# A change to a kernel

A Trainium2 kernel in Tile for eight cores. Each change is traced through the code before it is run; then its result is given, and at the end why.

## The inputs

From the reference program:

~~~python
kernel_name = 'mk_decoder_postln_d1_seqx_r4_4b40fe'
~~~

The reference program's inputs, by name, type and shape, before any split over the cores:

~~~text
x: bfloat16 [4, 1024, 256]
ctx_1024: bfloat16 [4, 64, 256]
L0_attn_Wq: bfloat16 [256, 256]
L0_attn_bq: bfloat16 [256]
L0_attn_Wk: bfloat16 [256, 256]
L0_attn_bk: bfloat16 [256]
L0_attn_Wv: bfloat16 [256, 256]
L0_attn_bv: bfloat16 [256]
L0_attn_Wo: bfloat16 [256, 256]
L0_attn_bo: bfloat16 [256]
L0_xattn_Wq: bfloat16 [256, 256]
L0_xattn_bq: bfloat16 [256]
L0_xattn_Wkv: bfloat16 [512, 256]
L0_xattn_bkv: bfloat16 [512]
L0_xattn_Wo: bfloat16 [256, 256]
L0_xattn_bo: bfloat16 [256]
L0_ffn_ln1_w: bfloat16 [256]
L0_ffn_ln1_b: bfloat16 [256]
L0_ffn_w_qkv: bfloat16 [256, 768]
L0_ffn_w_proj: bfloat16 [256, 256]
L0_ffn_ln2_w: bfloat16 [256]
L0_ffn_ln2_b: bfloat16 [256]
L0_ffn_gate_w: bfloat16 [256, 8]
L0_ffn_gate_b: bfloat16 [8]
L0_ffn_w1: bfloat16 [8, 256, 1024]
L0_ffn_w2: bfloat16 [8, 1024, 256]
~~~

## The kernel

This version passes the check below. Parts that the changes do not touch are left out, as marked.

~~~python
from contextlib import ExitStack
import numpy as np
import ml_dtypes
import concourse.bass as bass
from concourse import mybir
from concourse.libnrt import PhysicalAddress, get_dma_mask_from_physical, logical_to_physical_core_id
F32 = mybir.dt.float32
BF = mybir.dt.bfloat16
I32 = mybir.dt.int32
I16 = mybir.dt.int16
ALU = mybir.AluOpType
ACT = mybir.ActivationFunctionType
AX = mybir.AxisListType
ET = mybir.EngineType
PSUM = bass.MemoryType.PSUM
EPS = 1e-5
MAGIC = 1.5 * 2.0 ** 29
NS = 1024
BLK = 64
NBLK = 15
def input_shard_spec():
    b = (("core_a", "core_b"), None, None)
    return {
        "x": b,
        "ctx_1024": b,
        "L0_attn_Wq": (None, "hbm"),
        "L0_attn_Wk": (None, "hbm"),
        "L0_attn_bq": ("hbm",),
        "L0_attn_bk": ("hbm",),
    }
def dft_tables():
    s = np.arange(512)[:, None].astype(np.float64)
    g = np.arange(256)[None, :].astype(np.float64)
    w = 2 * np.pi / NS
    ev = np.concatenate([np.cos(w * 2 * g * s), np.sin(w * 2 * g * s)], axis=1)
    ev[:, 256] = (-1.0) ** np.arange(512)
    od = np.concatenate([np.cos(w * (2 * g + 1) * s), np.sin(w * (2 * g + 1) * s)], axis=1)
    evi = ev.T * (2.0 / NS)
    evi[0] *= 0.5
    evi[256] *= 0.5
    odi = od.T * (2.0 / NS)
    return [np.ascontiguousarray(t).astype(ml_dtypes.bfloat16) for t in (ev, od, evi, odi)]
def cap(t, off, dims):
    a = t[:]
    return bass.AP(tensor=a.tensor, offset=a.offset + off, ap=[tuple(a.ap[0])] + [tuple(d) for d in dims])
def pair_send(tc, cc, dst, slot, src_of):
    n = None
    for arm in tc.SwitchCoreId([ET.Pool], n=128):
        r = arm.logical % 8
        peer = logical_to_physical_core_id(arm.logical - r + (r ^ 1), arm.node_id_4, trn_type="TRN2")
        mask = get_dma_mask_from_physical(arm.pa.phys, peer)
        pa = PhysicalAddress.from_phys(peer)
        cc.remote_dma(dst, src_of(r), remote_sem=cc.sems[slot], pid=pa.pnc, routing_id=pa.rid, dma_engine_mask=mask)
        k = bin(mask).count("1")
        assert n in (None, k)
        n = k
    return n
def kernel(tc, ins, outs):
    nc = tc.nc
    out = outs[0]
    I = {k.replace("L0_", ""): v for k, v in ins.items()}
    x, ctx = I["x"], I["ctx_1024"]
    GROUP = [list(range(8))]
    PAIRS = [[0, 1], [2, 3], [4, 5], [6, 7]]
    def const(arr, name):
        return nc.inline_tensor(np.ascontiguousarray(arr), name=name)
    tE, tO, tEi, tOi = dft_tables()
# ... lines 68 to 75 left out
    fc = np.concatenate([
        (e8[None, :] <= e8[:, None]).astype(np.float32).reshape(-1),
        (8 - e8).astype(np.float32),
        np.tile(BLK * e8, (8, 1)).astype(np.float32).reshape(-1),
# ... lines 80 to 94 left out
    cst = es.enter_context(tc.tile_pool(name="cst", bufs=1))
    big = es.enter_context(tc.tile_pool(name="big", bufs=1))
    work = es.enter_context(tc.tile_pool(name="work", bufs=2))
    lnp = es.enter_context(tc.tile_pool(name="lnp", bufs=4))
    es1 = ExitStack()
    s1 = es1.enter_context(tc.tile_pool(name="s1", bufs=1))
    XN = s1.tile([128, 8, 256], BF, name="XN")
    nc.sync.dma_start(out=XN[:], in_=x[0].rearrange("(k p) c -> p k c", p=128))
    TE = s1.tile([128, 4, 512], BF, name="TE")
    nc.scalar.dma_start(out=TE[:], in_=cE[:, :].rearrange("(k p) f -> p k f", p=128))
    TO = s1.tile([128, 4, 512], BF, name="TO")
    nc.sync.dma_start(out=TO[:], in_=cO[:, :].rearrange("(k p) f -> p k f", p=128))
    WQK = cst.tile([128, 2, 256], BF, name="WQK")
    nc.scalar.dma_start(out=WQK[:, :, 0:128], in_=I["attn_Wq"][:, :].rearrange("(k p) f -> p k f", p=128))
    nc.scalar.dma_start(out=WQK[:, :, 128:256], in_=I["attn_Wk"][:, :].rearrange("(k p) f -> p k f", p=128))
    bqk = cst.tile([1, 256], BF, name="bqk")
    nc.scalar.dma_start(out=bqk[:, 0:128], in_=I["attn_bq"][None, :])
    nc.scalar.dma_start(out=bqk[:, 128:256], in_=I["attn_bk"][None, :])
    TEI = s1.tile([128, 4, 512], BF, name="TEI")
    nc.sync.dma_start(out=TEI[:], in_=cEi[:, :].rearrange("(k p) f -> p k f", p=128))
    TOI = s1.tile([128, 4, 512], BF, name="TOI")
    nc.sync.dma_start(out=TOI[:], in_=cOi[:, :].rearrange("(k p) f -> p k f", p=128))
    CB = cst.tile([128, 384], BF, name="CB")
    nc.sync.dma_start(out=CB[:], in_=c_bf[:, :])
    ident, Lst, BDm = CB[:, 0:128], CB[:, 128:256], CB[:, 256:384]
    CF = cst.tile([128, 402], F32, name="CF")
# ... lines 121 to 128 left out
    WV = s1.tile([128, 2, 2, 128], BF, name="WV")
    WO = s1.tile([128, 2, 256], BF, name="WO")
    rows = s1.tile([16, 128], BF, name="rows")
# ... lines 132 to 141 left out
    brow = cst.tile([1, 5, 256], BF, name="brow")
# ... lines 143 to 147 left out
    X16 = s1.tile([16, 256], BF, name="X16")
    nc.sync.dma_start(out=X16[:], in_=x[0, 0:16, :])
    CTX = s1.tile([64, 256], BF, name="CTX")
    nc.sync.dma_start(out=CTX[:], in_=ctx[0])
    XW = s1.tile([128, 2, 256], BF, name="XW")
    nc.sync.dma_start(out=XW[:], in_=I["xattn_Wq"][:, :].rearrange("(k p) c -> p k c", p=128))
    XKV = s1.tile([128, 4, 256], BF, name="XKV")
    nc.sync.dma_start(out=XKV[:], in_=I["xattn_Wkv"][:, :].rearrange("(k p) c -> p k c", p=128))
    XO = s1.tile([128, 2, 256], BF, name="XO")
    nc.sync.dma_start(out=XO[:], in_=I["xattn_Wo"][:, :].rearrange("(k p) c -> p k c", p=128))
    XR = cst.tile([128, 4, 256], BF, name="XR")
    for par in range(2):
# ... lines 160 to 163 left out
    WQKV = cst.tile([128, 2, 768], BF, name="WQKV")
    nc.sync.dma_start(out=WQKV[:], in_=I["ffn_w_qkv"][:, :].rearrange("(k p) c -> p k c", p=128))
    WP = cst.tile([128, 2, 256], BF, name="WP")
    nc.sync.dma_start(out=WP[:], in_=I["ffn_w_proj"][:, :].rearrange("(k p) c -> p k c", p=128))
    GW = cst.tile([128, 2, 8], BF, name="GW")
    nc.sync.dma_start(out=GW[:], in_=I["ffn_gate_w"][:, :].rearrange("(k p) c -> p k c", p=128))
    W1 = big.tile([128, 8, 2, 1024], BF, name="W1")
    W2 = big.tile([128, 8, 8, 256], BF, name="W2")
# ... lines 172 to 174 left out
    ones_r = cst.tile([1, 512], BF, name="ones_r")
    nc.vector.memset(ones_r[:], 1.0)
    ones_f = cst.tile([1, 128], F32, name="ones_f")
    nc.vector.memset(ones_f[:], 1.0)
    ones_b = cst.tile([128, 128], BF, name="ones_b")
    nc.gpsimd.memset(ones_b[:], 1.0)
    ones_bf32 = cst.tile([128, 128], F32, name="ones_bf32")
    nc.gpsimd.memset(ones_bf32[:], 1.0)
    dc = cst.tile([1, 128], BF, name="dc")
    nc.vector.memset(dc[:], 0.0)
    nc.vector.memset(dc[:, 0:1], float(NS))
    nhalf = cst.tile([128, 4], F32, name="nhalf")
    nc.gpsimd.memset(nhalf[:], -0.5)
    zero8 = cst.tile([128, 8], F32, name="zero8")
    nc.gpsimd.memset(zero8[:], 0.0)
    neg1 = cst.tile([128, 1], F32, name="neg1")
    nc.gpsimd.memset(neg1[:], -1.0)
    epsc = cst.tile([128, 2], F32, name="epsc")
    nc.gpsimd.memset(epsc[:, 0:1], EPS)
    nc.gpsimd.memset(epsc[:, 1:2], EPS * EPS)
    slot_i = cst.tile([128, NBLK * BLK], I16, name="slot_i")
    nc.gpsimd.iota(slot_i[:], pattern=[[1, NBLK * BLK]], base=0, channel_multiplier=0, allow_small_or_imprecise_dtypes=True)
    o_all = big.tile([128, 8, 4, 256], BF, name="o_all")
    sw_in = cst.tile([128, 512], BF, name="sw_in")
    xn_in = cst.tile([128, 2, 512], BF, name="xn_in")
    warm = cst.tile([128, 512], BF, name="warm")
    nc.vector.memset(warm[:], 0.0)
    U = s1.tile([128, 4, 256], BF, name="U")
    V = s1.tile([128, 4, 256], BF, name="V")
    nc.vector.tensor_tensor(out=U[:], in0=XN[:, 0:4, :], in1=XN[:, 4:8, :], op=ALU.add)
    nc.vector.tensor_tensor(out=V[:], in0=XN[:, 0:4, :], in1=XN[:, 4:8, :], op=ALU.subtract)
    sA = s1.tile([128, 1024], BF, name="sA")
    sB = s1.tile([128, 1024], BF, name="sB")
    with ExitStack() as st:
        p1 = st.enter_context(tc.tile_pool(name="p1", bufs=2, space=PSUM))
        wps = p1.tile([128, 512], F32, name="wps", bufs=1)
        for _ in range(10):
            nc.tensor.matmul(wps[:], lhsT=warm[:, 0:128], rhs=warm[:], start=True, stop=True)
        XF = [s1.tile([128, 2, 512], BF, name=f"XF{t}") for t in range(2)]
        for t, (src, tab) in enumerate(((U, TE), (V, TO))):
            for cc in range(2):
                ps = p1.tile([128, 512], F32, name="psx")
# ... lines 217 to 222 left out
        PF = []
        for t in range(2):
            q = p1.tile([128, 4, 256], F32, name="psq")
# ... lines 226 to 231 left out
            ks = s1.tile([128, 4, 128], F32, name="ks")
            nc.scalar.copy(out=ks[:], in_=q[:, :, 128:256])
            t12 = s1.tile([128, 4, 128], F32, name="t12")
            nc.vector.tensor_tensor(out=t12[:], in0=q[:, :, 0:128], in1=ks[:], op=ALU.mult)
            t3 = s1.tile([128, 2, 128], F32, name="t3")
            nc.vector.tensor_tensor(out=t3[:], in0=q[:, 2:4, 0:128], in1=ks[:, 0:2, :], op=ALU.mult)
            t4 = s1.tile([128, 2, 128], F32, name="t4")
            nc.vector.tensor_tensor(out=t4[:], in0=q[:, 0:2, 0:128], in1=ks[:, 2:4, :], op=ALU.mult)
            pf = work.tile([128, 4, 128], BF, name="pf")
# ... lines 241 to 246 left out
        for t, tab in enumerate((TEI, TOI)):
            ps = p1.tile([128, 512], F32, name="psx")
# ... lines 249 to 251 left out
        babs = s1.tile([128, 512], F32, name="babs")
        nc.scalar.activation(out=babs[:], in_=ab[1][:], func=ACT.Abs)
        hi = s1.tile([128, 512], F32, name="hi")
        nmx = work.tile([128, 1], F32, name="nmx")
        nc.vector.tensor_tensor_reduce(out=hi[:], in0=ab[0][:], in1=babs[:], scale=-1.0, scalar=3.0e38, op0=ALU.add, op1=ALU.min, accum_out=nmx[:])
        lo = s1.tile([128, 512], F32, name="lo")
        nc.vector.tensor_tensor(out=lo[:], in0=ab[0][:], in1=babs[:], op=ALU.subtract)
        sm = work.tile([128, 2], F32, name="sm")
        for q_, (src, sc) in enumerate(((hi, -1.0), (lo, 1.0))):
            nc.scalar.activation(out=cap(sA, 2 * q_, [(4, 256), (1, 2)]), in_=src[:].rearrange("p (a b) -> p a b", b=2), func=ACT.Exp, scale=sc, bias=nmx[:], accum_out=sm[:, q_:q_ + 1])
        rs = cst.tile([128, 1], F32, name="rs")
    cols = cst.tile([128, 16], F32, name="cols")
    Mw = cst.tile([128, 2, 256], BF, name="Mw")
    WqT = cst.tile([128, 2, 256], BF, name="WqT")
    WkvT = cst.tile([128, 2, 512], BF, name="WkvT")
    WoT = cst.tile([128, 2, 256], BF, name="WoT")
    KB = cst.tile([128, 2, 8, 64], BF, name="KB")
    VB = cst.tile([128, 8, 34], BF, name="VB")
    GWf = cst.tile([128, 2, 8], F32, name="GWf")
    gbf = cst.tile([1, 8], F32, name="gbf")
    colb = cst.tile([128, 2], BF, name="colb")
    qkb = cst.tile([128, 4], F32, name="qkb")
    bob = cst.tile([128, 256], F32, name="bob")
    bvp = cst.tile([1, 256], BF, name="bvp")
    GWs = cst.tile([128, 2, 8], F32, name="GWs")
    nc.gpsimd.tensor_copy(out=GWf[:], in_=GW[:])
    nc.gpsimd.tensor_copy(out=gbf[:], in_=brow[:, 3, 0:8])
    gbc = cst.tile([128, 8], F32, name="gbc")
    GH = cst.tile([128, 2, 16], BF, name="GH")
    with ExitStack() as st:
        pp = st.enter_context(tc.tile_pool(name="pp", bufs=1, space=PSUM))
        def tr(dst, src, parts):
            ps = pp.tile([128, 128], BF, name="ptr", bufs=2)
            n_ = src.shape[1]
            nc.tensor.transpose(ps[:n_, :parts], src, ident[:parts, :parts])
            nc.scalar.copy(out=dst, in_=ps[:n_, :parts])
        tr(cols[:, 0:16], rows[:, :], 16)
        nc.scalar.copy(out=colb[:], in_=cols[:, 8:10])
        pgb = pp.tile([128, 512], F32, name="pm", bufs=1)
# ... lines 291 to 297 left out
        gcs = work.tile([128, 8], F32, name="gcs")
        nc.scalar.mul(out=gcs[:], in_=pgb[:, 8:16], mul=1.0 / 256)
        for c in range(2):
            nc.gpsimd.tensor_tensor(out=GWs[:, c, :], in0=GWs[:, c, :], in1=gcs[:], op=ALU.subtract)
            nc.gpsimd.tensor_copy(out=GH[:, c, 0:8], in_=GWs[:, c, :])
            nc.gpsimd.tensor_tensor(out=GH[:, c, 8:16], in0=GWs[:, c, :], in1=GH[:, c, 0:8], op=ALU.subtract)
        nc.gpsimd.tensor_tensor(out=rs[:], in0=sm[:, 0:1], in1=sm[:, 1:2], op=ALU.add)
        nc.gpsimd.tensor_tensor(out=rs[:], in0=rs[:], in1=neg1[:], op=ALU.pow)
        pbo = pp.tile([128, 512], F32, name="pm", bufs=1)
        nc.tensor.matmul(pbo[:, 0:256], lhsT=ones_r[:, 0:128], rhs=brow[:, 2, :], start=True, stop=True)
        nc.scalar.copy(out=bob[:], in_=pbo[:, 0:256])
        xT16 = cst.tile([128, 2, 16], BF, name="xT16")
        for c in range(2):
            tr(xT16[:, c, :], X16[:, c * 128:(c + 1) * 128], 16)
        ctxT = cst.tile([128, 2, 2, 64], BF, name="ctxT")
# ... lines 313 to 320 left out
        for a in range(2):
            ps = pp.tile([128, 512], F32, name="pm", bufs=1)
            for c in range(2):
                nc.tensor.matmul(ps[:, 0:16], lhsT=WV[:, c, a, :], rhs=xT16[:, c, :], start=(c == 0), stop=(c == 1))
            vT = work.tile([128, 16], F32, name="vT")
            nc.scalar.activation(out=vT[:], in_=ps[:, 0:16], func=ACT.Identity, bias=cols[:, 4 + a:5 + a])
            bd = work.tile([128, 8, 16], BF, name="bd")
            nc.gpsimd.tensor_tensor(out=bd[:], in0=BDm.rearrange("p (h i) -> p h i", h=8), in1=vT[:, None, :].to_broadcast([128, 8, 16]), op=ALU.mult)
            ps2 = pp.tile([128, 512], F32, name="pm", bufs=1)
            nc.tensor.matmul(ps2[:, 0:256], lhsT=bd[:].rearrange("p h i -> p (h i)"), rhs=WO[:, a, :], start=True, stop=True)
            if a == 0:
                nc.scalar.mul(out=Mw[:, a, :], in_=ps2[:, 0:256], mul=rs[:, 0:1])
            else:
                nc.scalar.copy(out=Mw[:, a, :], in_=ps2[:, 0:256])
        for f in range(2):
            ps = pp.tile([128, 512], F32, name="pm", bufs=1)
            for c in range(2):
                nc.tensor.matmul(ps[:, 0:64], lhsT=WkvT[:, c, f * 128:(f + 1) * 128], rhs=ctxT[:, c, 0, :], start=(c == 0), stop=(c == 1))
            kT = work.tile([128, 64], BF, name="kT")
            nc.scalar.activation(out=kT[:], in_=ps[:, 0:64], func=ACT.Identity, bias=cols[:, 2 + f:3 + f])
            nc.gpsimd.tensor_scalar(out=kT[:], in0=kT[:], scalar1=0.25, scalar2=1.0, op0=ALU.mult, op1=ALU.mult)
            nc.gpsimd.tensor_tensor(out=KB[:, f], in0=kT[:, None, :].to_broadcast([128, 8, 64]), in1=BDm.rearrange("p (h i) -> p h i", h=8)[:, :, 0:1].to_broadcast([128, 8, 64]), op=ALU.mult)
        ps = pp.tile([128, 512], F32, name="pm", bufs=1)
        for c in range(2):
            nc.tensor.matmul(ps[:, 0:256], lhsT=ctxT[:, c].rearrange("p d k -> p (d k)"), rhs=WkvT[:, c, 256:512], start=(c == 0), stop=False)
        nc.tensor.matmul(ps[:, 0:256], lhsT=ones_r[:, 0:128], rhs=brow[:, 1, :], start=False, stop=True)
        nc.gpsimd.memset(VB[:], 0.0)
        nc.gpsimd.memset(VB[0:64, :, 16:17], 1.0)
# ... lines 349 to 352 left out
        psb = pp.tile([128, 16], F32, name="psb", bufs=1)
# ... lines 354 to 360 left out
        bvc = work.tile([128, 2], BF, name="bvc")
        nc.scalar.copy(out=bvc[:], in_=psb[:, 8:10])
        ps = pp.tile([128, 512], F32, name="pm", bufs=1)
# ... lines 364 to 366 left out
        for c in range(2):
            nc.gpsimd.tensor_scalar(out=WQKV[:, c, :], in0=WQKV[:, c, :], scalar1=cols[:, 6 + c:7 + c], scalar2=1.0, op0=ALU.mult, op1=ALU.mult)
    nc.gpsimd.memset(o_all[:], 0.0)
    cur, nxt = sA, sB
    def stage(o, i0, i1, omax, omin):
        nc.vector.tensor_tensor(out=cap(nxt, *omax), in0=cap(cur, *i0), in1=cap(cur, *i1), op=ALU.max)
        nc.vector.tensor_tensor(out=cap(nxt, *omin), in0=cap(cur, *i0), in1=cap(cur, *i1), op=ALU.min)
    def uniform(base, n, s):
        a = (base, [(2 * s, n // (2 * s)), (1, s)])
        b = (base + s, [(2 * s, n // (2 * s)), (1, s)])
        stage(None, a, b, a, b)
# ... lines 378 to 397 left out
    o0 = nxt[:, bass.ds(h_v * 512, 512)]
    nc.vector.tensor_tensor(out=o0, in0=cap(cur, *a), in1=cap(cur, *b), op=ALU.max)
    o1 = nxt[:, bass.ds(512 - h_v * 512, 512)]
    nc.vector.tensor_tensor(out=o1, in0=cap(cur, *a), in1=cap(cur, *b), op=ALU.min)
    cur, nxt = nxt, cur
    sends = None
    for base in (512, 0):
        c0, n0 = cur, nxt
        a = (base, [(2, 256)])
        b = (base + 1, [(2, 256)])
        nc.vector.tensor_tensor(out=cap(n0, *a), in0=cap(c0, *a), in1=cap(c0, *b), op=ALU.max)
        nc.vector.tensor_tensor(out=cap(n0, *b), in0=cap(c0, *a), in1=cap(c0, *b), op=ALU.min)
        c0, n0 = n0, c0
        for bit in range(7, -1, -1):
# ... lines 412 to 414 left out
            if bit == 0:
                n0 = cst.tile([128, 512], BF, name=f"srt{base}")
                oa = (0, a[1])
                ob = (s, b[1])
            else:
                oa, ob = a, b
            nc.vector.tensor_tensor(out=cap(n0, *oa), in0=cap(c0, *a), in1=cap(c0, *b), op=ALU.max)
            nc.vector.tensor_tensor(out=cap(n0, *ob), in0=cap(c0, *a), in1=cap(c0, *b), op=ALU.min)
            c0, n0 = n0, c0
        if base == 512:
            theirs = cst.tile([128, 512], BF, name="theirs")
            nc.scalar.mul(out=theirs[:], in_=c0[:], mul=rs[:, 0:1])
        else:
            mine = c0
    with tc.collective(replica_groups=GROUP, alternate_barrier_sems=True, shared_outs=[sw_in[:]], sems=1) as cc:
        n = pair_send(tc, cc, sw_in[:], 0, lambda r: theirs[:])
        cc.wait_inc(cc.sems[0], n, acquire=[sw_in[:]])
    es1.close()
    def ln_stats(src, twice=False):
        k = 2 if twice else 1
        b6 = lnp.tile([128, 6], F32, name="b6")
        nc.vector.bn_stats(out=b6[:], in_=src)
        mv = lnp.tile([128, 2], F32, name="mv")
        nc.vector.bn_aggr(out=mv[:], in_=b6[:])
        lnv = lnp.tile([128, 2], F32, name="lnv")
        nc.scalar.activation(out=lnv[:, 0:1], in_=mv[:, 1:2], func=ACT.Ln, bias=epsc[:, 0:1])
        if twice:
            nc.scalar.activation(out=lnv[:, 1:2], in_=mv[:, 1:2], func=ACT.Ln, scale=1.0 + EPS, bias=epsc[:, 1:2])
        rstd = lnp.tile([128, 2], F32, name="rstd")
        nc.scalar.activation(out=rstd[:, 0:k], in_=lnv[:, 0:k], func=ACT.Exp, scale=-0.5)
        return mv, rstd
    def ln_apply_act(dst, src, mv, rstd):
        nmr = lnp.tile([128, 1], F32, name="nmr")
        nc.vector.scalar_tensor_tensor(out=nmr[:], in0=mv[:, 0:1], scalar=-1.0, in1=rstd[:, 0:1], op0=ALU.mult, op1=ALU.mult)
        nc.scalar.activation(out=dst, in_=src, func=ACT.Identity, scale=rstd[:, 0:1], bias=nmr[:])
    def ln_apply(dst, src, mv, rstd, i=0):
        nc.vector.tensor_scalar(out=dst, in0=src, scalar1=mv[:, 0:1], scalar2=rstd[:, i:i + 1], op0=ALU.subtract, op1=ALU.mult)
    x2 = cst.tile([128, 4, 256], F32, name="x2")
    xnT = cst.tile([128, 2, 512], BF, name="xnT")
    es2 = ExitStack()
    s2 = es2.enter_context(tc.tile_pool(name="s2", bufs=1))
    x1 = s2.tile([128, 4, 256], F32, name="x1")
    x1T = s2.tile([128, 2, 512], BF, name="x1T")
    qT = s2.tile([128, 2, 512], BF, name="qT")
    T4 = range(4)
    def rows_of(i):
        return slice(i * 128, (i + 1) * 128)
    with ExitStack() as st:
        p2 = st.enter_context(tc.tile_pool(name="p2", bufs=4, space=PSUM))
        wk = st.enter_context(tc.tile_pool(name="wk", bufs=4))
        def bank(dt=F32):
            return p2.tile([128, 512 if dt == F32 else 1024], dt, name="bk")
        def heat(n, src=None):
            ps = bank()
            for _ in range(n):
                w_ = src.shape[-1]
                nc.tensor.matmul(ps[:, 0:w_], lhsT=warm[:, 0:128], rhs=src[:], start=True, stop=True)
        heat(5, theirs)
        po = [bank() for _ in T4]
        for i in T4:
            o = po[i][:, 0:256]
            nc.tensor.matmul(o, lhsT=ident, rhs=XR[:, i, :], start=True, stop=False)
            nc.tensor.matmul(o, lhsT=ones_r[:, 0:128], rhs=brow[:, 0, :], start=False, stop=False)
        for i in T4:
            nc.tensor.matmul(po[i][:, 0:256], lhsT=sw_in[:, rows_of(i)], rhs=Mw[:, 1, :], start=False, stop=False)
        for i in T4:
            nc.tensor.matmul(po[i][:, 0:256], lhsT=mine[:, rows_of(i)], rhs=Mw[:, 0, :], start=False, stop=True)
        x1b = []
        for i in T4:
            o = po[i][:, 0:256]
            mv, rstd = ln_stats(o)
            t = wk.tile([128, 256], BF, name="x1b")
            ln_apply(t[:], o, mv, rstd)
            x1b.append(t)
            ln_apply_act(x1[:, i, :], o, mv, rstd)
            nc.gpsimd.tensor_tensor(out=x1[:, i, :], in0=x1[:, i, :], in1=bob[:], op=ALU.add)
        for i in T4:
            pt = bank(BF)
            for c in range(2):
                nc.tensor.transpose(pt[:, c * 128:(c + 1) * 128], x1b[i][:, c * 128:(c + 1) * 128], ident)
            nc.scalar.copy(out=x1T[:, :, rows_of(i)], in_=pt[:, 0:256].rearrange("p (c t) -> p c t", c=2))
        for i in T4:
            ps = bank()
            for f in range(2):
                for c in range(2):
                    nc.tensor.matmul(ps[:, f * 128:(f + 1) * 128], lhsT=WqT[:, c, f * 128:(f + 1) * 128], rhs=x1T[:, c, rows_of(i)], start=(c == 0), stop=(c == 1))
            nc.scalar.activation(out=qT[:, 0, rows_of(i)], in_=ps[:, 0:128], func=ACT.Identity, bias=cols[:, 0:1])
            nc.vector.tensor_scalar(out=qT[:, 1, rows_of(i)], in0=ps[:, 128:256], scalar1=cols[:, 1:2], scalar2=None, op0=ALU.add)
        P = []
        for i in T4:
            pn = p2.tile([128, 2, 512], F32, name="pn", bufs=2)
            for f in range(2):
                nc.tensor.matmul(pn[:, f, :], lhsT=qT[:, f, rows_of(i)], rhs=KB[:, f].rearrange("p h k -> p (h k)"), start=True, stop=True)
            nm = wk.tile([128, 16, 1], F32, name="nm")
            sv = pn[:].rearrange("p f (h k) -> p (f h) k", k=64)
            nc.vector.tensor_reduce(out=nm[:], in_=sv, axis=AX.X, op=ALU.max)
            sd = wk.tile([128, 16, 64], F32, name="sd", bufs=2)
            nc.vector.tensor_tensor(out=sd[:], in0=sv, in1=nm[:].to_broadcast([128, 16, 64]), op=ALU.subtract)
            t = wk.tile([128, 1024], BF, name="P")
            nc.scalar.activation(out=t[:], in_=sd[:].rearrange("p h k -> p (h k)"), func=ACT.Exp)
            P.append(t)
        PT = []
        for i in T4:
            pt = bank(BF)
            for j in range(8):
                nc.tensor.transpose(pt[:, j * 128:(j + 1) * 128], P[i][:, j * 128:(j + 1) * 128], ident)
            t = wk.tile([128, 8, 128], BF, name="PT")
            nc.scalar.copy(out=t[:].rearrange("p j t -> p (j t)"), in_=pt[:])
            PT.append(t)
        yb = []
        for i in T4:
            py = bank()
            for j in range(8):
                nc.tensor.matmul(py[:, j * 34:(j + 1) * 34], lhsT=PT[i][:, j, :], rhs=VB[:, j, :], start=True, stop=True)
            pyv = py[:, 0:272].rearrange("p (j a) -> p j a", a=17)
            ri = wk.tile([128, 16, 1], F32, name="ri")
            nc.vector.reciprocal(out=ri[:], in_=pyv[:, :, 16:17])
            t = wk.tile([128, 256], BF, name="yb")
            nc.vector.tensor_tensor(out=t[:].rearrange("p (h d) -> p h d", h=16), in0=pyv[:, :, 0:16], in1=ri[:].to_broadcast([128, 16, 16]), op=ALU.mult)
            yb.append(t)
        yT = []
        for i in T4:
            pt = bank(BF)
            for c in range(2):
                nc.tensor.transpose(pt[:, c * 128:(c + 1) * 128], yb[i][:, c * 128:(c + 1) * 128], ident)
            t = wk.tile([128, 256], BF, name="yT")
            nc.scalar.copy(out=t[:], in_=pt[:, 0:256])
            yT.append(t)
        xh1 = []
        for i in T4:
# ... lines 545 to 548 left out
            z = wk.tile([128, 256], F32, name="z")
            nc.vector.tensor_tensor(out=z[:], in0=o, in1=x1[:, i, :], op=ALU.add)
            mv, rstd = ln_stats(z[:], twice=True)
            t = wk.tile([128, 256], BF, name="xh1")
            ln_apply(t[:], z[:], mv, rstd, 1)
            xh1.append(t)
            nmr = lnp.tile([128, 1], F32, name="nmr2")
            nc.gpsimd.tensor_scalar(out=nmr[:], in0=mv[:, 0:1], scalar1=rstd[:, 0:1], scalar2=-1.0, op0=ALU.mult, op1=ALU.mult)
            nc.gpsimd.tensor_scalar(out=x2[:, i, :], in0=z[:], scalar1=rstd[:, 0:1], scalar2=nmr[:], op0=ALU.mult, op1=ALU.add)
        for i in T4:
            heat(3, yT[3])
            pt = bank(BF)
            for c in range(2):
                nc.tensor.transpose(pt[:, c * 128:(c + 1) * 128], xh1[i][:, c * 128:(c + 1) * 128], ident)
            nc.scalar.copy(out=xnT[:, :, rows_of(i)], in_=pt[:, 0:256].rearrange("p (c t) -> p c t", c=2))
    es2.close()
    with tc.collective(replica_groups=GROUP, alternate_barrier_sems=True, shared_outs=[xn_in[:]], sems=1) as cc:
        n = pair_send(tc, cc, xn_in[:], 0, lambda r: xnT[:])
        cc.wait_inc(cc.sems[0], n, acquire=[xn_in[:]])
    s4 = es.enter_context(tc.tile_pool(name="s4", bufs=1))
    x3 = s4.tile([128, 4, 256], F32, name="x3")
    xh2b = s4.tile([128, 4, 256], BF, name="xh2b")
    of = s4.tile([128, 4, 256], BF, name="of")
    lg = s4.tile([128, 4, 8], F32, name="lg")
    es3 = ExitStack()
    s3 = es3.enter_context(tc.tile_pool(name="s3", bufs=1))
    QT = s3.tile([128, 2, 2, 512], BF, name="QT")
    KT = [s3.tile([128, 2, 512], BF, name=f"KT{s}") for s in range(2)]
    qbm = s3.tile([128, 2, 2], F32, name="qbm")
    for v in range(2):
        nc.gpsimd.tensor_tensor(out=qbm[:, v, :], in0=qkb[:, 0:2], in1=par_mask[:, v:v + 1].to_broadcast([128, 2]), op=ALU.mult)
    VV = [s3.tile([128, 4, 16, 17], BF, name=f"VV{s}") for s in range(2)]
    for s in range(2):
        nc.gpsimd.memset(VV[s][:, :, :, 16:17], 1.0)
    with ExitStack() as st:
        p4 = st.enter_context(tc.tile_pool(name="p4", bufs=1, space=PSUM))
        ptp = st.enter_context(tc.tile_pool(name="ptp", bufs=3))
        wk = st.enter_context(tc.tile_pool(name="wk3", bufs=2))
        def gbank(dt=F32):
            return p4.tile([128, 512 if dt == F32 else 1024], dt, name="gb", bufs=2)
        def q_proj(g, th):
            ps = gbank()
            tok = slice(th * 256, (th + 1) * 256)
            for c in range(2):
                nc.tensor.matmul(ps[:, 0:256], lhsT=WQKV[:, c, g * 128:(g + 1) * 128], rhs=xnT[:, c, tok], start=(c == 0), stop=(c == 1))
            nc.vector.tensor_scalar(out=QT[:, 0, g, tok], in0=ps[:, 0:256], scalar1=qkb[:, g:g + 1], scalar2=par_mask[:, 0:1], op0=ALU.add, op1=ALU.mult)
            if g == 0 and th == 0:
                nc.scalar.activation(out=QT[:, 1, g, tok], in_=ps[:, 0:256], func=ACT.Identity, scale=par_mask[:, 1:2], bias=qbm[:, 1, g:g + 1])
            else:
                nc.vector.tensor_scalar(out=QT[:, 1, g, tok], in0=ps[:, 0:256], scalar1=qkb[:, g:g + 1], scalar2=par_mask[:, 1:2], op0=ALU.add, op1=ALU.mult)
        def k_proj(s, src, g, lo_, n_, eng="dve"):
            ps = gbank()
            tok = slice(lo_, lo_ + n_)
            for c in range(2):
                nc.tensor.matmul(ps[:, 0:n_], lhsT=WQKV[:, c, 256 + g * 128:384 + g * 128], rhs=src[:, c, tok], start=(c == 0), stop=(c == 1))
            if eng == "act":
                nc.scalar.activation(out=KT[s][:, g, tok], in_=ps[:, 0:n_], func=ACT.Identity, bias=qkb[:, 2 + g:3 + g])
            else:
                nc.vector.tensor_scalar(out=KT[s][:, g, tok], in0=ps[:, 0:n_], scalar1=qkb[:, 2 + g:3 + g], scalar2=None, op0=ALU.add)
        def v_proj(s, src, i):
            ps = gbank()
            for c in range(2):
                nc.tensor.matmul(ps[:, 0:256], lhsT=src[:, c, i * 128:(i + 1) * 128], rhs=WQKV[:, c, 512:768], start=(c == 0), stop=(c == 1))
            nc.vector.tensor_copy(out=VV[s][:, i, :, 0:16], in_=ps[:, 0:256].rearrange("p (h d) -> p h d", h=16))
        def post(i, py):
            ri = wk.tile([128, 16, 1], F32, name="ri")
            nc.vector.reciprocal(out=ri[:], in_=py[:, :, 16:17])
            yb = wk.tile([128, 256], BF, name="yb")
            nc.vector.tensor_tensor(out=yb[:].rearrange("p (h d) -> p h d", h=16), in0=py[:, :, 0:16], in1=ri[:].to_broadcast([128, 16, 16]), op=ALU.mult)
            return yb
        G = {"yT": {}, "hl": {}, "rstd": {}}
        def steps(tiles, ybs):
            def flip(i):
                pt = gbank(BF)
                for c in range(2):
                    nc.tensor.transpose(pt[:, c * 128:(c + 1) * 128], ybs[i][:, c * 128:(c + 1) * 128], ident)
                G["yT"][i] = wk.tile([128, 256], BF, name="yT")
                nc.vector.tensor_copy(out=G["yT"][i][:], in_=pt[:, 0:256])
            def proj(i):
                ps = gbank()
                o = ps[:, 0:256]
                nc.tensor.matmul(o, lhsT=ones_r[:, 0:128], rhs=bvp[:], start=True, stop=False)
                for c in range(2):
                    nc.tensor.matmul(o, lhsT=G["yT"][i][:, c * 128:(c + 1) * 128], rhs=WP[:, c, :], start=False, stop=(c == 1))
                nc.vector.tensor_tensor(out=x3[:, i, :], in0=o, in1=x2[:, i, :], op=ALU.add)
                hl = wk.tile([128, 2, 256], BF, name="hl")
                nc.vector.tensor_copy(out=hl[:, 0, :], in_=x3[:, i, :])
                nc.vector.tensor_tensor(out=hl[:, 1, :], in0=x3[:, i, :], in1=hl[:, 0, :], op=ALU.subtract)
                G["hl"][i] = hl
                mv, rstd = ln_stats(x3[:, i, :])
                ln_apply(xh2b[:, i, :], x3[:, i, :], mv, rstd)
                nc.gpsimd.tensor_tensor(out=x3[:, i, :], in0=x3[:, i, :], in1=x2[:, i, :], op=ALU.add)
                G["rstd"][i] = rstd
            def gate(i):
                pt = gbank(BF)
                for t in range(2):
                    for c in range(2):
                        k = 2 * t + c
                        nc.tensor.transpose(pt[:, k * 128:(k + 1) * 128], G["hl"][i][:, t, c * 128:(c + 1) * 128], ident)
                xT = wk.tile([128, 2, 2, 128], BF, name="xT")
                nc.vector.tensor_copy(out=xT[:].rearrange("p t c n -> p (t c n)"), in_=pt[:, 0:512])
                plg = gbank()
                for c in range(2):
                    nc.tensor.matmul(plg[:, 0:16], lhsT=xT[:, 0, c, :], rhs=GH[:, c, :], start=(c == 0), stop=False, skip_group_check=True)
                for c in range(2):
                    nc.tensor.matmul(plg[:, 0:8], lhsT=xT[:, 1, c, :], rhs=GH[:, c, 0:8], start=False, stop=(c == 1), skip_group_check=True)
                la = wk.tile([128, 8], F32, name="la")
                nc.vector.scalar_tensor_tensor(out=la[:], in0=plg[:, 8:16], scalar=G["rstd"][i][:, 0:1], in1=gbc[:], op0=ALU.mult, op1=ALU.add)
                nc.vector.scalar_tensor_tensor(out=lg[:, i, :], in0=plg[:, 0:8], scalar=G["rstd"][i][:, 0:1], in1=la[:], op0=ALU.mult, op1=ALU.add)
            return [(lambda f=f, i=i: f(i)) for f in (flip, proj, gate) for i in tiles]
        units = [(qh, s, hp, kp) for qh in range(2) for s in range(2) for kp in range(2) for hp in range(8)]
        def heads_of(hp):
            return [8 * (hp // 4) + 2 * (2 * (hp % 2) + a) + (hp // 2) % 2 for a in range(2)]
        pys = {}
        sc = {}
        def scores(u):
            qh, s, hp, kp = units[u]
            g, par = hp // 4, (hp // 2) % 2
            ps = p4.tile([128, 2, 2, 256], F32, name="psc", bufs=2)
            for kk in range(2):
                kc = 2 * kp + kk
                for a in range(2):
                    r0 = 64 * (hp % 2) + 32 * a
                    nc.tensor.matmul(ps[:, a, kk, :], lhsT=KT[s][r0:r0 + 32, g, kc * 128:(kc + 1) * 128], rhs=QT[r0:r0 + 32, par, g, qh * 256:(qh + 1) * 256], start=True, stop=True)
            sc[u] = ps
        q_proj(0, 0)
        k_proj(0, xnT, 0, 0, 256, "act")
        scores(0)
        scores(1)
        v_proj(0, xnT, 0)
        v_proj(0, xnT, 1)
        q_proj(1, 0)
        k_proj(0, xnT, 1, 0, 256)
        k_proj(0, xnT, 0, 256, 256)
        k_proj(0, xnT, 1, 256, 256)
        v_proj(0, xnT, 2)
        v_proj(0, xnT, 3)
        later = [lambda: k_proj(1, xn_in, 0, 0, 512), lambda: k_proj(1, xn_in, 1, 0, 512)]
        later += [lambda i=i: v_proj(1, xn_in, i) for i in range(4)]
        later += [lambda g=g: q_proj(g, 1) for g in range(2)]
        ybs = {}
        early = []
        for u, (qh, s, hp, kp) in enumerate(units):
            if s == 0 and hp == 0 and kp == 0:
                for t in range(2):
                    pys[2 * qh + t] = p4.tile([128, 16, 17], F32, name=f"py{t}")
            pt = ptp.tile([128, 2, 2, 256], BF, name="pt4")
            nc.scalar.activation(out=pt[:], in_=sc.pop(u)[:], func=ACT.Exp, scale=0.25)
            if u + 2 < len(units):
                scores(u + 2)
            for a in range(2):
                hd = heads_of(hp)[a]
                for kk in range(2):
                    kc = 2 * kp + kk
                    for t in range(2):
                        nc.tensor.matmul(pys[2 * qh + t][:, hd, :], lhsT=pt[:, a, kk, t * 128:(t + 1) * 128], rhs=VV[s][:, kc, hd, :], start=(u % 32 == 0 and a == 0 and kk == 0), stop=(u % 32 == 31 and a == 1 and kk == 1), skip_group_check=True)
            if u >= 6 and later:
                later.pop(0)()
            if u in (31, 63):
                for t in range(2):
                    ybs[2 * qh + t] = post(2 * qh + t, pys[2 * qh + t])
            if u >= 34 and early:
                early.pop(0)()
            if u == 31:
                early = steps([0, 1], ybs)
        for f_ in steps([2, 3], ybs):
            f_()
        rstd = G["rstd"][3]
        dum = lnp.tile([128, 1], F32, name="dum")
        nc.scalar.activation(out=dum[:], in_=rstd[:, 0:1], func=ACT.Gelu_apprx_tanh)
    es3.close()
    PM = s4.tile([128, 4, NBLK * BLK], BF, name="PM")
    PMT = s4.tile([128, 8, 512], BF, name="PMT")
    xs = s4.tile([128, 2, NBLK * BLK], BF, name="xs")
    with ExitStack() as st:
        p5 = st.enter_context(tc.tile_pool(name="p5", bufs=1, space=PSUM))
        mx = work.tile([128, 4, 1], F32, name="mx")
        nc.vector.tensor_reduce(out=mx[:], in_=lg[:], axis=AX.X, op=ALU.max)
        key = work.tile([128, 4, 8], F32, name="key")
        nc.vector.tensor_tensor(out=key[:], in0=lg[:], in1=mx[:].to_broadcast([128, 4, 8]), op=ALU.is_ge)
        nc.vector.tensor_tensor(out=key[:], in0=key[:], in1=rev8[:, None, :].to_broadcast([128, 4, 8]), op=ALU.mult)
        nc.vector.tensor_reduce(out=mx[:], in_=key[:], axis=AX.X, op=ALU.max)
        oh = work.tile([128, 4, 8], BF, name="oh")
        nc.vector.tensor_tensor(out=oh[:], in0=key[:], in1=mx[:].to_broadcast([128, 4, 8]), op=ALU.is_equal)
        prk = p5.tile([128, 5, 8], F32, name="prk", bufs=1)
        for j in range(4):
            nc.tensor.matmul(prk[:, 4, :], lhsT=ones_b[:], rhs=oh[:, j, :], start=(j == 0), stop=(j == 3))
        for i in range(4):
            for j in range(i):
                nc.tensor.matmul(prk[:, i, :], lhsT=ones_b[:], rhs=oh[:, j, :], start=(j == 0), stop=False)
            nc.tensor.matmul(prk[:, i, :], lhsT=Lst, rhs=oh[:, i, :], start=(i == 0), stop=True)
        nb = work.tile([128, 8], F32, name="nb")
        nc.vector.tensor_scalar(out=nb[:], in0=prk[:, 4, :], scalar1=31.5, scalar2=MAGIC, op0=ALU.add, op1=ALU.add)
        nc.vector.tensor_scalar(out=nb[:], in0=nb[:], scalar1=MAGIC, scalar2=None, op0=ALU.subtract)
        end = work.tile([128, 8], F32, name="end")
        nc.vector.tensor_tensor_scan(out=end[:], data0=nb[:], data1=zero8[:], initial=0.0, op0=ALU.add, op1=ALU.add)
        bas = work.tile([128, 8], F32, name="bas")
        nc.vector.tensor_tensor(out=bas[:], in0=end[:], in1=nb[:], op=ALU.subtract)
        pin = work.tile([128, 512], BF, name="pin")
        nc.scalar.activation(out=pin[:], in_=xh2b[:, 0:2, :].rearrange("p i c -> p (i c)"), func=ACT.Identity, bias=nb[:, 0:1])
        hps = p5.tile([128, 512], F32, name="hps", bufs=1)
        for _ in range(6):
            nc.tensor.matmul(hps[:], lhsT=warm[:, 0:128], rhs=pin[:], start=True, stop=True)
        rk = work.tile([128, 4, 8], F32, name="rk")
        nc.vector.tensor_tensor(out=rk[:], in0=prk[:, 0:4, :], in1=bas[:, None, :].to_broadcast([128, 4, 8]), op=ALU.add)
        nc.vector.tensor_tensor(out=rk[:], in0=rk[:], in1=oh[:], op=ALU.mult)
        pos = work.tile([128, 4], F32, name="pos")
        nc.vector.tensor_reduce(out=pos[:], in_=rk[:], axis=AX.X, op=ALU.add)
        ecmp = work.tile([1, 16, 8], F32, name="ecmp")
        nc.vector.tensor_tensor(out=ecmp[:], in0=blk[0:1], in1=end[0:1, None, :].to_broadcast([1, 16, 8]), op=ALU.is_ge)
        eb = work.tile([1, 16], F32, name="eb")
        nc.vector.tensor_reduce(out=eb[:], in_=ecmp[:], axis=AX.X, op=ALU.add)
        ebi = work.tile([1, 16], I32, name="ebi")
        nc.vector.tensor_scalar(out=ebi[:], in0=eb[:], scalar1=7.0, scalar2=2048.0, op0=ALU.min, op1=ALU.mult)
        for i in range(4):
            nc.vector.tensor_scalar(out=PM[:, i, :], in0=slot_i[:], scalar1=pos[:, i:i + 1], scalar2=None, op0=ALU.is_equal)
        ppos = p5.tile([128, 512], F32, name="ppos", bufs=1)
        for i in range(4):
            dg = work.tile([128, 128], F32, name="dg")
            nc.scalar.mul(out=dg[:], in_=identf, mul=pos[:, i:i + 1])
            nc.tensor.matmul(ppos[:, i * 128:(i + 1) * 128], lhsT=ones_bf32[:], rhs=dg[:], start=True, stop=True)
        posr = work.tile([128, 512], I16, name="posr")
        nc.scalar.copy(out=posr[:], in_=ppos[:])
    with ExitStack() as st:
        p6 = st.enter_context(tc.tile_pool(name="p6", bufs=1, space=PSUM))
        wb = st.enter_context(tc.tile_pool(name="wb", bufs=4))
# ... lines 775 to 777 left out
        def copies(b):
            rv = nc.values_load(ebi[0:1, b:b + 1], engines=(ET.DVE, ET.Activation), min_val=0, max_val=7 * 2048, skip_runtime_bounds_check_because="clamped to the last expert")
            w1b = wb.tile([128, 2, 1024], BF, name="w1b")
            (nc.scalar.copy if b == 0 else nc.vector.tensor_copy)(out=w1b[:].rearrange("p k h -> p (k h)"), in_=W1f[:, bass.ds(rv, 2048)])
            w2b = wb.tile([128, 8, 256], BF, name="w2b")
            if b % 3 == 2:
                nc.scalar.copy(out=w2b[:].rearrange("p k h -> p (k h)"), in_=W2f[:, bass.ds(rv, 2048)])
            else:
                nc.vector.tensor_copy(out=w2b[:].rearrange("p k h -> p (k h)"), in_=W2f[:, bass.ds(rv, 2048)])
            wts[b] = (w1b, w2b)
        hTs = {}
        def first(b):
            w1b = wts[b][0]
            ph = p6.tile([128, 8, 64], F32, name="ph", bufs=2)
            for hc in range(8):
                for c in range(2):
                    nc.tensor.matmul(ph[:, hc, :], lhsT=w1b[:, c, hc * 128:(hc + 1) * 128], rhs=xs[:, c, b * 64:(b + 1) * 64], start=(c == 0), stop=(c == 1))
            hT = wb.tile([128, 8, 64], BF, name="hT")
            nc.scalar.activation(out=hT[:], in_=ph[:], func=ACT.Gelu_apprx_tanh)
            hTs[b] = hT
        copies(0)
        for lo_, hi_ in ((0, 256), (256, 512), (512, 960)):
            for c in range(2):
                ps = p6.tile([128, 512], F32, name="pg", bufs=2)
                for i in range(4):
                    nc.tensor.matmul(ps[:, 0:hi_ - lo_], lhsT=xh2b[:, i, c * 128:(c + 1) * 128], rhs=PM[:, i, lo_:hi_], start=(i == 0), stop=(i == 3))
                nc.scalar.activation(out=xs[:, c, lo_:hi_], in_=ps[:, 0:hi_ - lo_], func=ACT.Identity, scale=cols[:, 10 + c:11 + c], bias=cols[:, 12 + c:13 + c])
            if lo_ == 0:
                copies(1)
        for k in range(8):
            nc.vector.tensor_scalar(out=PMT[:, k, :], in0=posr[:], scalar1=slotid[:, k:k + 1], scalar2=None, op0=ALU.is_equal)
        pmo = [p6.tile([128, 2, 256], F32, name=f"pmo{j}", bufs=1) for j in range(2)]
# ... lines 810 to 812 left out
        for q in range(npair):
# ... lines 814 to 821 left out
            pyb = p6.tile([128, 256], F32, name="pyb", bufs=2)
            for hc in range(8):
                for b in blks:
                    r0 = 64 * (b % 2)
                    nc.tensor.matmul(pyb[r0:r0 + 64, :], lhsT=hTs[b][:, hc, :], rhs=wts[b][1][:, hc, :], start=(hc == 0), stop=(hc == 7))
            n_ = 64 * len(blks)
            yb = wb.tile([128, 256], BF, name="ybm")
            nc.vector.tensor_copy(out=yb[:n_], in_=pyb[:n_])
            for i in range(4):
                nc.tensor.matmul(pmo[i // 2][:, i % 2, :], lhsT=PMT[:n_, q, i * 128:(i + 1) * 128], rhs=yb[:n_], start=(q == 0 and i % 2 == 0), stop=False, skip_group_check=True)
        for q in range(2):
            mv = lnp.tile([128, 2, 2], F32, name="mvf")
            for k in range(2):
                i = 2 * q + k
                nc.vector.tensor_tensor(out=x3[:, i, :], in0=pmo[q][:, k, :], in1=x3[:, i, :], op=ALU.add)
                b6 = lnp.tile([128, 6], F32, name="b6")
                nc.vector.bn_stats(out=b6[:], in_=x3[:, i, :])
                nc.vector.bn_aggr(out=mv[:, k, :], in_=b6[:])
            rstd = lnp.tile([128, 2], F32, name="rstd")
            nc.gpsimd.tensor_scalar(out=rstd[:], in0=mv[:, :, 1], scalar1=EPS, scalar2=1.0, op0=ALU.add, op1=ALU.mult)
            nc.gpsimd.tensor_tensor(out=rstd[:], in0=rstd[:], in1=nhalf[:, 0:2], op=ALU.pow)
            for k in range(2):
                i = 2 * q + k
                nc.vector.tensor_scalar(out=of[:, i, :], in0=x3[:, i, :], scalar1=mv[:, k, 0:1], scalar2=rstd[:, k:k + 1], op0=ALU.subtract, op1=ALU.mult)
                nc.scalar.copy(out=o_all[:, 0, i, :], in_=of[:, i, :])
    with tc.collective(replica_groups=GROUP, alternate_barrier_sems=True, shared_outs=[o_all[:]], sems=4) as cc:
        total = 0
        for arm in tc.SwitchCoreId([ET.Pool], n=128):
            r = arm.logical % 8
            dst = logical_to_physical_core_id(arm.logical - r, arm.node_id_4, trn_type="TRN2")
            if r:
                mask = get_dma_mask_from_physical(arm.pa.phys, dst)
                pa = PhysicalAddress.from_phys(dst)
                for i in range(4):
                    cc.remote_dma(o_all[:, r, i, :], of[:, i, :], remote_sem=cc.sems[i], pid=pa.pnc, routing_id=pa.rid, dma_engine_mask=mask)
            else:
                cc.wait_entry_barrier(synchronizes=[o_all[:, 1:8]])
                cnt = 0
                for q in range(1, 8):
                    src = logical_to_physical_core_id(arm.logical + q, arm.node_id_4, trn_type="TRN2")
                    cnt += bin(get_dma_mask_from_physical(src, dst)).count("1")
                for i in range(4):
                    cc.wait_inc(cc.sems[i], cnt, acquire=[o_all[:, 1:8, i, :]])
    for i in range(4):
        for par in range(2):
            o = out[:, :, :].rearrange("b (h q i j) c -> i q j (b h) c", h=2, q=2, i=4)
            (nc.sync if par else nc.scalar).dma_start(out=o[i, par], in_=o_all[par::2, :, i, :])
    es.close()
~~~

## The check

Each version is built for the chip and then run in the instruction-level simulator with its race detector on. The run must end, and the outputs must be finite and agree with the reference within bounds. A version can fail by a data race, a semaphore race, a deadlock, NaN or inf, wrong values, a read of memory that it has not written, or a refusal by the build. The simulator fills memory that was never written with NaN and refuses most reads of bytes that still belong to an earlier tile. Tile gives a tile its slot at its first write; tiles of one tag take their slots in the order in which the code first writes them, while other ready work may be reordered; a deadlock over slots is found when the kernel is built. The race detector takes semaphore waits and drains, with what follows from them, as order. Queue order serves between TensorE's matmuls and transposes, except in the row-tile case below; on another engine it does not order a compute instruction's write after an earlier compute instruction's read, whatever the distance. It also counts as data races, when nothing orders them, two engines on one PSUM bank and 32-partition quadrant, reads included; two matmuls from different row tiles of one tiling mode into one bank and quadrant; and two Pool instructions in which different Q7 cores both read or both write the same 16 partitions, the cores being counted from each operand's start partition. A wait on an engine's compute instruction covers its earlier compute instructions. Most reads of SBUF or PSUM bytes last written under another tensor's name are refused, padding included.

## Change 1, to the kernel above

~~~diff
--- before.py
+++ after.py
@@ -656,6 +656,44 @@
                 nc.vector.scalar_tensor_tensor(out=la[:], in0=plg[:, 8:16], scalar=G["rstd"][i][:, 0:1], in1=gbc[:], op0=ALU.mult, op1=ALU.add)
                 nc.vector.scalar_tensor_tensor(out=lg[:, i, :], in0=plg[:, 0:8], scalar=G["rstd"][i][:, 0:1], in1=la[:], op0=ALU.mult, op1=ALU.add)
             return [(lambda f=f, i=i: f(i)) for f in (flip, proj, gate) for i in tiles]
+        flag = wk.tile([1, 1], I32, name="flag", bufs=1)
+        qkm = wk.tile([128, 4, 2], F32, name="qkm", bufs=1)
+        over = wk.tile([128, 2], BF, name="over", bufs=1)
+        bnd = wk.tile([128, 2], BF, name="bnd", bufs=1)
+        def bound_parts():
+            nc.vector.tensor_reduce(out=qkm[:, 0, :], in_=QT[:].rearrange("p v g t -> p g v t"), axis=AX.XY, op=ALU.max, apply_absolute_value=True)
+            for s in range(2):
+                nc.vector.tensor_reduce(out=qkm[:, 1 + s, :], in_=KT[s][:], axis=AX.X, op=ALU.max, apply_absolute_value=True)
+        def bound_heads():
+            nc.vector.tensor_tensor(out=qkm[:, 3, :], in0=qkm[:, 1, :], in1=qkm[:, 2, :], op=ALU.max)
+            nc.vector.tensor_tensor(out=bnd[:], in0=qkm[:, 3, :], in1=qkm[:, 0, :], op=ALU.mult)
+            ps = gbank()
+            nc.tensor.matmul(ps[:, 0:2], lhsT=BDm, rhs=bnd[:], start=True, stop=True)
+            nc.vector.tensor_scalar(out=over[:], in0=ps[:, 0:2], scalar1=236.0, scalar2=None, op0=ALU.is_gt)
+        def bound_flag():
+            ps = gbank()
+            nc.tensor.matmul(ps[0:1, 0:2], lhsT=ones_b[:, 0:1], rhs=over[:], start=True, stop=True)
+            cnt = wk.tile([1, 1], F32, name="cnt", bufs=1)
+            nc.vector.tensor_reduce(out=cnt[:], in_=ps[0:1, 0:2], axis=AX.X, op=ALU.add)
+            nc.vector.tensor_copy(out=flag[:], in_=cnt[:])
+        def exact(i, py):
+            for hd in range(16):
+                g, par, r0 = hd // 8, hd % 2, 32 * ((hd % 8) // 2)
+                ps = p4.tile([128, 2, 512], F32, name="psc", bufs=2)
+                for s in range(2):
+                    nc.tensor.matmul(ps[:, s, :], lhsT=QT[r0:r0 + 32, par, g, i * 128:(i + 1) * 128], rhs=KT[s][r0:r0 + 32, g, :], start=True, stop=True)
+                nm = wk.tile([128, 1], F32, name="nmf")
+                nc.vector.tensor_reduce(out=nm[:], in_=ps[:], axis=AX.XY, op=ALU.max, negate=True)
+                nc.vector.tensor_scalar(out=nm[:], in0=nm[:], scalar1=0.25, scalar2=None, op0=ALU.mult)
+                pf_ = ptp.tile([128, 2, 512], BF, name="pt4")
+                nc.scalar.activation(out=pf_[:], in_=ps[:], func=ACT.Exp, scale=0.25, bias=nm[:])
+                pt = gbank(BF)
+                for k in range(8):
+                    nc.tensor.transpose(pt[:, k * 128:(k + 1) * 128], pf_[:, k // 4, (k % 4) * 128:(k % 4 + 1) * 128], ident)
+                pT = ptp.tile([128, 8, 128], BF, name="pt4")
+                nc.vector.tensor_copy(out=pT[:].rearrange("p k t -> p (k t)"), in_=pt[:])
+                for k in range(8):
+                    nc.tensor.matmul(py[:, hd, :], lhsT=pT[:, k, :], rhs=VV[k // 4][:, k % 4, hd, :], start=(hd == 0 and k == 0), stop=(hd == 15 and k == 7), skip_group_check=True)
         units = [(qh, s, hp, kp) for qh in range(2) for s in range(2) for kp in range(2) for hp in range(8)]
         def heads_of(hp):
             return [8 * (hp // 4) + 2 * (2 * (hp % 2) + a) + (hp // 2) % 2 for a in range(2)]
@@ -686,6 +724,7 @@
         later = [lambda: k_proj(1, xn_in, 0, 0, 512), lambda: k_proj(1, xn_in, 1, 0, 512)]
         later += [lambda i=i: v_proj(1, xn_in, i) for i in range(4)]
         later += [lambda g=g: q_proj(g, 1) for g in range(2)]
+        later += [bound_parts, bound_heads, bound_flag]
         ybs = {}
         early = []
         for u, (qh, s, hp, kp) in enumerate(units):
@@ -713,6 +752,15 @@
                 early = steps([0, 1], ybs)
         for f_ in steps([2, 3], ybs):
             f_()
+        unsafe = nc.values_load(flag[0:1, 0:1], engines=(ET.PE, ET.DVE, ET.Activation, ET.Pool), min_val=0, max_val=256, skip_runtime_bounds_check_because="a count of heads")
+        with tc.If(unsafe > 0):
+            for qh in range(2):
+                for t in range(2):
+                    py = p4.tile([128, 16, 17], F32, name=f"py{t}")
+                    exact(2 * qh + t, py)
+                    ybs[2 * qh + t] = post(2 * qh + t, py)
+                for f_ in steps([2 * qh, 2 * qh + 1], ybs):
+                    f_()
         rstd = G["rstd"][3]
         dum = lnp.tile([128, 1], F32, name="dum")
         nc.scalar.activation(out=dum[:], in_=rstd[:, 0:1], func=ACT.Gelu_apprx_tanh)
~~~

### Trace

1. Hunks in order.
 - Hunk 1a: new `wk` tiles `flag` [1,1] I32, `qkm` [128,4,2] F32, `over` and `bnd` [128,2] BF, all bufs=1.
 - Hunk 1b: `bound_parts`, `bound_heads`, `bound_flag` read `QT`, `KT`, `BDm`, `ones_b`. They use the `gb` PSUM tag and a `cnt` tile.
 - Hunk 1c: `exact(i, py)` uses tags `psc`, `pt4` (pool `ptp`), `gb`, `nmf`, and the caller's `py`.
 - Hunk 2: `later` grows by three entries.
 - Hunk 3: `values_load` of `flag`, then a `tc.If(unsafe > 0)` that redoes attention and `steps` for all four tiles. It writes `x3`, `xh2b`, `lg`, and new tiles of tags `py0`, `py1`, `yb`, `yT`, `hl`, `xT`, `la`, `b6`, `mv`, `lnv`, `rstd`. The line `rstd = G["rstd"][3]` stays behind it.

2. Does `bound_parts` run before its inputs are written? `later` had 2+4+2 = 8 entries and now has 11, popped one per unit from u = 6. The `KT[1]` projections are at u = 6 and 7, `v_proj` at 8 to 11, `q_proj(0,1)` and `q_proj(1,1)` at 12 and 13, and the three new ones at 14, 15 and 16. `QT` and both `KT` tiles are complete in program order by then, and Tile adds the waits. `early` starts at u = 34, so nothing crowds it.

3. Are the reduction shapes legal? `QT[:]` viewed as p g v t is [128,2,2,512]; reducing XY leaves [128,2], matching `qkm[:, 0, :]`. `KT[s][:]` over X leaves [128,2] into rows 1 and 2. Row 3 is written before `bnd` reads it. Every read of `qkm` therefore follows a write under the same name.

4. Does the bound compute the right thing? `BDm` is viewed elsewhere as 8 heads of 16, so its matmul sums the per-feature products within each head and repeats the sum over 16 partitions. `over` holds 0 or 1. The ones matmul counts at most 128·2 = 256, which agrees with `max_val=256`. The output `ps[0:1, 0:2]` is one partition, read by the Vector engine and cast to I32 in `flag`. All PSUM reads are by DVE and all SBUF writes are to fresh tiles.

5. PSUM room: `gb` takes 2 banks, `psc` is 128×2×2×256 F32, or 4 KiB, times 2 slots = 4 banks, and `py0`, `py1` take 2. The total is 8. In `exact`, `psc` is [128,2,512] F32, again 4 KiB, and `py` keeps its old shape, so nothing grows. `pt4` tiles are 2 KiB per partition as before. The new SBUF is 224 bytes per partition, each slot rounded up to 32 bytes.

6. Could row tiles collide in `exact`? For hd = 0 and 1, r0 = 0; for hd = 2, r0 = 32; for hd = 15, r0 = 96. Each head writes its own `psc` slot, one bank per s. A slot returns only after the reduce and the Exp of the head two back, so a different row tile reaches the same bank only behind those waits. That closes the question.

7. Head numbering: `heads_of(hp)` gives hd = 8g + 2·(r0/32) + par. `exact` inverts it: g = hd//8, par = hd%2, r0 = 32·((hd%8)//2). For hd = 13, g = 1, par = 1, r0 = 64, and 8+4+1 = 13. The key chunk index k runs 0..7 as `VV[k // 4][:, k % 4]`, matching the `pf_[:, k // 4, ...]` slice. Softmax: `nm` is minus the maximum times 0.25, with the Exp scale 0.25, so the exponent is at most 0.

8. Accumulation in `py`: start only at hd = 0, k = 0. The Trainium skill's PSUM page says such a matmul clears the bits of the whole bank in its quadrants, so later heads' first matmuls overwrite their own 17 columns and then add. hd = 15, k = 7 stops. Sound.

9. Can slots inside the block run out? `yb` has 2 slots; qh = 0 takes two, its flips consume them, and qh = 1 takes two more. `yT`, `hl` follow the same rhythm. `pt4` needs `pf_` and `pT` per head out of 3. `py{t}` has one slot, last read by `post` at u = 63 before the block. No cycle appears.

10. What survives the block? `x3`, `xh2b` and `lg` were allocated in `s4` and written by the unconditional `steps`. If the block is skipped, the first results stand under the same tile names. If taken, `proj` rebuilds `x3` from `o` and `x2`, so nothing is added twice.

11. `G["rstd"]` is different. Inside `proj`, `mv, rstd = ln_stats(x3[:, i, :])` calls `lnp.tile([128, 2], F32, name="rstd")`, a new tile on each call, and `G["rstd"][i] = rstd` rebinds the Python entry. (`ln_stats` is listed as partly left out; its printed body shows this allocation and the return.) Python traces the body of `tc.If` whatever the runtime value. With qh = 1, i = 3, entry 3 is rebound to a tile whose only write, the Exp activation, lies inside the conditional.

12. Then comes, outside the block, `rstd = G["rstd"][3]` and `nc.scalar.activation(out=dum[:], in_=rstd[:, 0:1], ...)`. When `unsafe` is 0, is that tile's slot written? The tag has 4 slots; the unconditional tiles 0..3 used them, and the conditional four reuse them. On a skipped branch the bytes read were last written under an earlier `rstd` tile's name. The check refuses such a read even if the value would be finite and `dum` unused.

13. Is the branch skipped? The threshold 236 on a sum of |q|max·|k|max means a scaled score of 59. The unshifted `func=ACT.Exp, scale=0.25` already passes with finite values, and x is normalised before the projections, so small scores are likely. The drawn magnitudes are not printed. One core with flag 0 is enough for the refused read. If every core took the branch, the write would precede the read.

14. Weighing: slots, banks, head maps, accumulation and the bound all close. The remaining fault is step 12, a read after the block of a tile written only inside it. It occurs on any schedule as long as some core's flag is 0, which step 13 makes the likely case. Less likely is a builder complaint about the conditional or the reduce options. The expected first failure is the `dum` activation reading bytes that still belong to an earlier `rstd` tile.

Verdict before the run: it reads memory that it has not written, or goes out of bounds (chance of passing: 17 in 100).

### Result

The version read memory that it had not written, or went out of bounds.

~~~text
concourse.bass_interp.WorkerFailure: Worker process crashed during simulation: 1 (exit code 1), 2 (exit code 1), 3 (exit code 1), 4 (exit code 1), 5 (exit code 1), 6 (exit code 1), 7 (exit code 1), 8 (exit code 1)
Worker 1 raised RuntimeError: Attempt to read data for sbuf tensor rstd_4439 (id: 526) accessed memory that's potentially conflicting with
- rstd_2532 (line 443, id: 294)
(The other workers' errors are in this exception's `raised`, and on stderr.)
~~~

## Trying a fix

Step 12 found it: rstd_4439 (id 526) is the tile bound in the skipped block, and rstd_2532 (id 294, line 443) is the older owner of its bytes. The read needs a tile written on both paths; `lg` is one, without extending an old `rstd` slot's life past the block.

~~~diff
--- before.py
+++ after.py
@@ -762,7 +762,6 @@
                 for f_ in steps([2 * qh, 2 * qh + 1], ybs):
                     f_()
-        rstd = G["rstd"][3]
         dum = lnp.tile([128, 1], F32, name="dum")
-        nc.scalar.activation(out=dum[:], in_=rstd[:, 0:1], func=ACT.Gelu_apprx_tanh)
+        nc.scalar.activation(out=dum[:], in_=lg[:, 3, 0:1], func=ACT.Gelu_apprx_tanh)
     es3.close()
     PM = s4.tile([128, 4, NBLK * BLK], BF, name="PM")
~~~

`lg[:, 3, :]` is written by the unconditional `gate(3)` and keeps its name and bytes whether or not the block runs. No tile, slot or bank is added, and `dum` is read nowhere. The later code reads only `x3`, `xh2b` and `lg` from this part, all written on both paths. What remains is a hidden ordering fault where a skipped block joins later work; that seems unlikely. Chance of passing: 86 in 100.

The patched version passed the check.

The pass confirms that a source written on both paths cures the refused read; the patched version was not run on a chip. `bound_flag` and the exact block stay. The `dum` activation now follows `gate(3)` instead of `proj(3)`, a little more order than before. `xh2b[:, 3, 0:1]`, which `proj` writes on both paths, would be another source. The taken branch was likely not run, so its code is not proven.

## Why change 1 failed

The deciding rule comes from the check: most reads of SBUF or PSUM bytes last written under another tensor's name are refused, and the `dum` activation's read is one of them. Before the change no conditional stood between the `steps([2, 3], ybs)` loop and the `dum` activation, so entry 3 of `G["rstd"]` named a tile that had been written. Only the checker objects: by the printed code `dum` is never read, so stale data would reach no output.

The trace in hindsight. One remark is false: step 11 says that `ln_stats` is listed as partly left out, but it is printed whole. Its conclusion stands. Step 11 decided the case, by following `G["rstd"][i] = rstd` through Python tracing, and step 12 followed it to the refused read. The slot count recounts: four unconditional `rstd` tiles from `steps` and four conditional ones on a tag of 4 slots, which eight earlier `ln_stats` calls had used too. Step 13 estimated the branch from unprinted input magnitudes; the message makes a skipped branch likely on worker 1, and the other workers' errors are not shown. The patched version keeps the bound, the head maps and the block, and its pass showed no second fault on the path that ran. The claims of steps 6 to 9 about the inside of the block rest on the code and the build, since the taken branch was likely not run.

To carry over. When a change puts a tile-allocating helper inside `tc.If`, check every Python dictionary or name it rebinds that is used after the block: a later read that also runs when the branch is skipped must name a tile written on that path too.
